# A change to a kernel

A Trainium2 kernel in Tile. Each change is traced through the code before it is run; then its result is given, and at the end why.

## The inputs

From the reference program:

~~~python
kernel_name = 'mk_adaln_ffn_d2_seqx_r4_dd6d52'
~~~

The reference program's inputs, by name, type and shape:

~~~text
x: float32 [128, 64, 1024]
cond_128: float32 [128, 128]
fside_S_0: float32 [64]
L0_cond_W0: float32 [128, 128]
L0_cond_b0: float32 [128]
L0_cond_W1: float32 [128, 128]
L0_cond_b1: float32 [128]
L0_cond_W2: float32 [128, 8]
L0_cond_b2: float32 [8]
L0_cond_weight: float32 [8, 64, 64, 1]
L0_cond_bias_k: float32 [8, 64]
L0_ffn_A: float32 [1024, 128]
L0_ffn_B: float32 [1024, 128]
L0_ffn_bias: float32 [1024]
L1_cond_weight: float32 [64, 16, 9]
L1_cond_c_weight: float32 [64, 128]
L1_ffn_W_up: float32 [1024, 1024]
L1_ffn_gate_w: float32 [4, 1024]
L1_ffn_expert_bias: float32 [4]
L1_ffn_lora_A: float32 [4, 8, 1024]
L1_ffn_lora_B: float32 [4, 1024, 8]
~~~

## The kernel

This version passes the check below.

~~~python
from contextlib import ExitStack
import numpy as np
import concourse.bass as bass
import concourse.tile as tile
from concourse import mybir
from concourse.masks import make_identity
from concourse._compat import with_exitstack
F32 = mybir.dt.float32
AF = mybir.ActivationFunctionType
ALU = mybir.AluOpType
AX = mybir.AxisListType
PSUM = bass.MemoryType.PSUM
P = 128
NB, CH, L = 128, 64, 1024
NPAIR = NB // 2
GP = 2
NG = NPAIR // GP
NC = L // P
Q = 8
GC = 16
NGC = CH // GC
BG = 2 * NGC
PAD = 4
E, R = 4, 8
ER = E * R
GL = E + ER
COLS = ((0, 340), (340, 342), (682, 342))
NX = 3
NBD = 3
FIRST = 4
PK = tuple(np.cumsum([0, P, P, 1, 1, P, 8, 8, CH, CH, E]).tolist())
@with_exitstack
def block(ctx: ExitStack, tc: tile.TileContext, a: dict, out: bass.AP):
    nc = tc.nc
    const = ctx.enter_context(tc.tile_pool(name="const", bufs=1))
    xpool = ctx.enter_context(tc.tile_pool(name="xpool", bufs=7))
    xtp = ctx.enter_context(tc.tile_pool(name="xtp", bufs=4))
    ps = ctx.enter_context(tc.tile_pool(name="ps", bufs=4, space=PSUM))
    psb = ctx.enter_context(tc.tile_pool(name="psb", bufs=1, space=PSUM))
    ps1 = ctx.enter_context(tc.tile_pool(name="ps1", bufs=1, space=PSUM))
    xbp = ctx.enter_context(tc.tile_pool(name="xbp", bufs=2))
    x1d = ctx.enter_context(tc.tile_pool(name="x1d", bufs=NX, space=bass.MemoryType.DRAM))
    bcp = ctx.enter_context(tc.tile_pool(name="bcp", bufs=3))
    z0p = ctx.enter_context(tc.tile_pool(name="z0p", bufs=2))
    cvp = ctx.enter_context(tc.tile_pool(name="cvp", bufs=1))
    ytp = ctx.enter_context(tc.tile_pool(name="ytp", bufs=2))
    sp = ctx.enter_context(tc.tile_pool(name="sp", bufs=2))
    dram = ctx.enter_context(tc.tile_pool(name="dram", bufs=1, space=bass.MemoryType.DRAM))
    ET = mybir.EngineType
    ctx.enter_context(tc.manual_schedule(engines={ET.PE, ET.Pool, ET.SP, ET.Activation, ET.DVE}))
    def bank(name):
        return ps.tile([P, 512], F32, tag="bank", name=name)
    def loaded(name, shape, src=None, pool=const, eng=nc.sync):
        t = pool.tile(shape, F32, tag=name, name=name)
        eng.dma_start(t, a[name] if src is None else src)
        return t
    ident = const.tile([P, P], F32, name="ident")
    make_identity(nc, ident)
    xs, xts, bds, bcs = {}, {}, {}, {}
    def load_x(pr, eng=nc.gpsimd):
        xts[pr] = xtp.tile([P, NC, P], F32, tag="xt", name=f"xt{pr}")
        xs[pr] = xpool.tile([P, L], F32, tag="x", name=f"x{pr}")
        eng.dma_start(xts[pr], a["xt"][pr])
        eng.dma_start(xs[pr], a["x"][pr])
    BD = []
    for i in range(NBD):
        t = const.tile([P, GP, 2, CH], F32, name=f"bd{i}")
        nc.vector.memset(t, 0.0)
        BD.append(t)
    pk = const.tile([P, PK[-1]], F32, name="pk")
    nc.sync.dma_start(pk[:, : PK[4]], a["pk"][:, : PK[4]])
    nc.sync.dma_start(pk[:, PK[4] :], a["pk"][:, PK[4] :])
    condT, w0, b0, b1, w1, w2, b2, cwT, fs, ebias = (pk[:, f:t] for f, t in zip(PK, PK[1:]))
    warm = const.tile([P, 1], F32, name="warm")
    nc.vector.memset(warm, 0.0)
    nc.scalar.activation(warm, warm, AF.Gelu)
    bk = loaded("bias_k", [8, CH])
    bt = loaded("B", [P, NC, P])
    load_x(0, nc.sync)
    at = loaded("AT", [P, L])
    wk = loaded("wk", [P, 8, 2, CH], eng=nc.scalar)
    fbias = loaded("ffn_bias", [P, L], a["ffn_bias"].unsqueeze(0).partition_broadcast(P), eng=nc.scalar)
    wups = []
    def load_wup(k, eng):
        first, n = COLS[k]
        cols = slice(first + GL if k else 0, first + GL + n)
        wups.append(const.tile([P, NC, cols.stop - cols.start], F32, name=f"wup{k}"))
        eng.dma_start(wups[k], a["wup"][:, :, cols])
    X = []
    for i in range(NX):
        t = cvp.tile([P, BG, P + 1], F32, tag=f"X{i}", name=f"X{i}")
        nc.gpsimd.memset(t[0 : P // 2, :, 0:1], 0.0)
        nc.gpsimd.memset(t[P // 2 : P, :, P : P + 1], 0.0)
        X.append(t)
    att = const.tile([P, 4, 32], F32, name="att")
    nc.gpsimd.memset(att, 0.0)
    ones = const.tile([P, P], F32, name="ones")
    nc.gpsimd.memset(ones, 1.0)
    rank = const.tile([P, E], F32, name="rank")
    for e in range(E):
        nc.gpsimd.memset(rank[:, e : e + 1], float(E - e))
    sel = const.tile([P, FIRST, CH, 2], F32, name="sel")
    nc.vector.tensor_copy(
        sel,
        ident[:, : 2 * FIRST].rearrange("p (t b) -> p t b", b=2).unsqueeze(2).to_broadcast([P, FIRST, CH, 2]),
    )
    aggd = dram.tile([NB, CH, CH], F32, name="aggd")
    smalld = dram.tile([NB, 2, CH], F32, name="smalld")
    def load_cond(g):
        if g * GP >= FIRST:
            bds[g] = BD[g % NBD]
            for b in range(2):
                nc.sync.dma_start(
                    bds[g].rearrange("(r two) t b o -> two r t b o", two=2)[b, :, :, b, :],
                    aggd.rearrange("(t two) r o -> two r t o", two=2)[b, :, g * GP : (g + 1) * GP],
                )
        bcs[g] = bcp.tile([P, GP, 2, 2, CH], F32, tag="bc", name=f"bc{g}")
        nc.sync.dma_start(
            bcs[g].rearrange("p t b k o -> p (t b k o)"),
            smalld[2 * g * GP : 2 * (g + 1) * GP]
            .rearrange("b k o -> (b k o)")
            .unsqueeze(0)
            .partition_broadcast(P),
        )
    def mlp(w, h, b, name):
        p = bank(f"p{name}")
        nc.tensor.matmul(p[:, :NB], w, h, start=True, stop=True)
        o = const.tile([P, NB], F32, tag=name, name=name)
        nc.scalar.activation(o, p[:, :NB], AF.Gelu, bias=b)
        return o
    def condition():
        h = mlp(w1, mlp(w0, condT, b0, "h0"), b1, "h1")
        p = bank("plogit")
        nc.tensor.matmul(p[:, :8], h, w2, start=True, stop=True)
        lg = const.tile([P, 8], F32, name="lg0")
        nc.vector.tensor_tensor(lg, p[:, :8], b2, ALU.add)
        nmx = const.tile([P, 1], F32, name="nmx")
        nc.vector.tensor_reduce(nmx, lg, AX.X, ALU.max, negate=True)
        ex = const.tile([P, 8], F32, name="ex")
        nc.scalar.activation(ex, lg, AF.Exp, bias=nmx)
        sm = const.tile([P, 1], F32, name="sm")
        nc.vector.tensor_reduce(sm, ex, AX.X, ALU.add)
        rs = const.tile([P, 1], F32, name="rs")
        nc.vector.reciprocal(rs, sm)
        nc.vector.tensor_scalar(att[:, :, :8], ex.unsqueeze(1).to_broadcast([P, 4, 8]), rs, None, ALU.mult)
    def turn_att():
        p = bank("pattT")
        nc.tensor.transpose(p[:, :P], att.rearrange("p j k -> p (j k)"), ident)
        nc.scalar.copy(attT, p[:, :P])
    bred = const.tile([P, P], F32, name="bred")
    def b_sums():
        p = bank("pbsum")
        nc.tensor.matmul(p[:8, :P], ones[:, :8], bred, start=True, stop=True)
        nc.tensor.matmul(p[:, P : P + 1], bred, ones[:, :1], start=True, stop=True)
        nc.scalar.copy(bs8, p[:8, :P])
        nc.scalar.copy(bsum, p[:, P : P + 1])
    attx, bdx, mv = {}, {}, {}
    def own_att(pr):
        p = bank(f"pattx{pr}")
        nc.tensor.matmul(p[:, :8], sel[:, pr].rearrange("p o b -> p (o b)"), att[:, 0, :8], start=True, stop=True)
        attx[pr] = const.tile([P, 8], F32, name=f"attx{pr}")
        nc.vector.tensor_copy(attx[pr], p[:, :8])
    def own_bias(pr):
        mv[pr] = const.tile([8, 2, CH], F32, name=f"mv{pr}")
        for b in range(2):
            nc.scalar.activation(mv[pr][:, b], bk, AF.Copy, scale=attT[:8, 2 * pr + b : 2 * pr + b + 1])
    def own_bd(pr):
        bdx[pr] = const.tile([P, 2, CH], F32, name=f"bdx{pr}")
        for k in range(8):
            w = attx[pr][:, k : k + 1]
            if k == 0:
                nc.vector.tensor_scalar(bdx[pr], wk[:, k], w, None, ALU.mult)
            else:
                nc.vector.scalar_tensor_tensor(bdx[pr], wk[:, k], w, bdx[pr], ALU.mult, ALU.add)
    bs8 = const.tile([8, P], F32, name="bs8")
    attT = const.tile([P, NB], F32, name="attT")
    bsum = const.tile([P, 1], F32, name="bsum")
    def condition_rest():
        p = bank("psmall")
        nc.tensor.matmul(p[:, :CH], attT[:8, :], bk, start=True, stop=True)
        nc.tensor.matmul(p[:, CH : 2 * CH], condT, cwT, start=True, stop=True)
        small = const.tile([NB, 2, CH], F32, name="small")
        nc.scalar.copy(small[:, 0], p[:, :CH])
        nc.vector.tensor_tensor(small[:, 1], p[:, CH : 2 * CH], fs, ALU.add)
        return small
    def agg_all():
        agg = const.tile([NB, 4, 2, 512], F32, name="agg")
        for h in range(2):
            ps4 = [bank(f"pagg{h}_{j}") for j in range(4)]
            for j in range(4):
                rows = slice(32 * j, 32 * (j + 1))
                nc.tensor.matmul(ps4[j], attT[rows, :], wa[rows, h], start=True, stop=True)
            for j in range(4):
                if j % 2:
                    nc.scalar.copy(agg[:, j, h], ps4[j])
                else:
                    nc.vector.tensor_copy(agg[:, j, h], ps4[j])
        nc.sync.dma_start(aggd.rearrange("b i o -> b (i o)"), agg.rearrange("b j h n -> b (j h n)"))
    xbs, z0s, yts, opened = {}, {}, {}, {}
    def layer0_in(pr):
        xt = xts.pop(pr)
        pxb = bank(f"pxb{pr}")
        for c in range(NC):
            nc.tensor.matmul(pxb[:, :P], xt[:, c, :], bt[:, c, :], start=(c == 0), stop=(c == NC - 1))
        xb = xbp.tile([P, P], F32, tag="xb", name=f"xb{pr}")
        nc.scalar.copy(xb, pxb[:, :P])
        xbs[pr] = xb
    def layer0_mix(pr):
        g, t = pr // GP, pr % GP
        own = pr < FIRST
        pz = bank(f"pz{pr}")
        bd = bdx[pr] if own else bds[g][:, t]
        nc.tensor.matmul(pz[:, :P], xbs.pop(pr), bd.rearrange("p b o -> p (b o)"), start=True, stop=not own)
        z0 = z0p.tile([P, P], F32, tag="z0", name=f"z0_{pr}")
        to = z0.rearrange("k (o b) -> k b o", b=2)
        pzv = pz[:, :P].rearrange("k (b o) -> k b o", b=2)
        if own:
            nc.tensor.matmul(pz[:, :P], bs8, mv[pr].rearrange("k b o -> k (b o)"), start=False, stop=True)
            nc.scalar.copy(to, pzv)
        else:
            nc.vector.scalar_tensor_tensor(to, bcs[g][:, t, :, 0, :], bsum, pzv, ALU.mult, ALU.add)
        z0s[pr] = z0
    def layer0_out(pr, cond=None):
        x, z0 = xs[pr], z0s.pop(pr)
        xt = X[pr % NX]
        d = x1d.tile([Q, P, P], F32, tag="x1d", name=f"x1d{pr}")
        dv = d.rearrange("q (c g) m -> (q c) g m", g=BG)
        h = P // 2
        for hf in range(2):
            cols = slice(hf * 512, (hf + 1) * 512)
            qs = slice(hf * Q // 2, (hf + 1) * Q // 2)
            pd = bank(f"pd{pr}_{hf}")
            nc.tensor.matmul(pd, z0, at[:, cols], start=True, stop=True)
            nc.vector.tensor_tensor(x[:, cols], pd, x[:, cols], ALU.add)
            nc.sync.dma_start(
                d[qs].rearrange("q r m -> r q m"), x[:, cols].rearrange("r (q m) -> r q m", m=P)
            )
        if cond is not None:
            nc.sync.dma_start(smalld, cond)
        nc.sync.dma_start(xt[h:, :, :P], dv[:h])
        nc.sync.dma_start(xt[:h, :, 1 : P + 1], dv[h:])
    def conv(pr, batches=(0, 1)):
        xt = X[pr % NX]
        if 0 in batches:
            yts[pr] = ytp.tile([P, Q, P], F32, tag="yt", name=f"yt{pr}")
        yt = yts[pr]
        for b in batches:
            pc = bank(f"pc{pr}_{b}")
            for g in range(NGC):
                for s in range(2):
                    nc.tensor.matmul(
                        pc[:, g * P : (g + 1) * P],
                        xt[:, 2 * g + b, s : s + P],
                        ws[:, g, s, :],
                        start=(s == 0),
                        stop=(s == 1),
                    )
            nc.vector.tensor_tensor(
                yt.rearrange("m q (o g two) -> m two g q o", two=2, g=NGC)[:, b],
                pc.rearrange("m (g q o) -> m g q o", g=NGC, q=Q),
                bcs[pr // GP][:, pr % GP, b, 1, :]
                .rearrange("m (g o) -> m g o", g=NGC)
                .unsqueeze(2)
                .to_broadcast([P, NGC, Q, GC]),
                ALU.add,
            )
    def ffn_bank(pr, k):
        x, yt = xs[pr], yts[pr]
        first, n = COLS[k]
        of = GL if k == 0 else 0
        if k == 0:
            opened[pr] = [
                psb.tile([P, 512], F32, tag="base0", name=f"pb0_{pr}"),
                psb.tile([P, 2, 512], F32, tag="base", name=f"pb{pr}"),
            ]
        pb = opened[pr][0] if k == 0 else opened[pr][1][:, k - 1]
        for c in range(NC):
            nc.tensor.matmul(
                pb[:, : of + n], yt[:, c, :], wups[k][:, c], start=(c == 0), stop=(c == NC - 1 and k == 0)
            )
        if k:
            return
        lg = sp.tile([P, E], F32, tag="lg", name=f"lg{pr}")
        nc.vector.tensor_tensor(lg, pb[:, :E], ebias, ALU.add)
        mx = sp.tile([P, 1], F32, tag="mx", name=f"mx{pr}")
        nc.vector.tensor_reduce(mx, lg, AX.X, ALU.max)
        sc = sp.tile([P, E], F32, tag="sc", name=f"sc{pr}")
        nc.vector.scalar_tensor_tensor(sc, lg, mx, rank, ALU.is_equal, ALU.mult)
        ms = sp.tile([P, 1], F32, tag="ms", name=f"ms{pr}")
        nc.vector.tensor_reduce(ms, sc, AX.X, ALU.max)
        oh = sp.tile([P, E], F32, tag="oh", name=f"oh{pr}")
        nc.vector.tensor_scalar(oh, sc, ms, None, ALU.is_equal)
        zm = sp.tile([P, 3, E, R], F32, tag="zm", name=f"zm{pr}")
        for j in range(3):
            nc.vector.tensor_tensor(
                zm[:, j],
                pb[:, E:GL].rearrange("p (e r) -> p e r", e=E),
                oh.unsqueeze(2).to_broadcast([P, E, R]),
                ALU.mult,
            )
        nc.vector.tensor_tensor(x[:, :n], pb[:, GL : GL + n], x[:, :n], ALU.add)
        opened[pr].append(zm)
    def ffn_turn(pr):
        zm = opened[pr].pop()
        pzt = ps1.tile([3 * ER, P], F32, tag="zt", name=f"pzt{pr}")
        nc.tensor.transpose(pzt, zm.rearrange("p k e r -> p (k e r)"), ident)
        zt = sp.tile([3 * ER, P], F32, tag="zts", name=f"zt{pr}")
        nc.scalar.copy(zt, pzt)
        opened[pr].append(zt)
    def ffn_out(pr):
        x = xs.pop(pr)
        _, pb, zt = opened.pop(pr)
        del yts[pr]
        pl = bank(f"pl{pr}")
        for k, (first, n) in enumerate(COLS):
            rows = slice(k * ER, (k + 1) * ER)
            to = pb[:, k - 1, :n] if k else pl[:, :n]
            nc.tensor.matmul(to, zt[rows, :], lb[rows, :n], start=(k == 0), stop=True)
        n = COLS[0][1]
        nc.vector.tensor_tensor(x[:, :n], pl[:, :n], x[:, :n], ALU.add)
        xv = x[:, n:].rearrange("p (k c) -> p k c", k=2)
        nc.vector.tensor_tensor(xv, pb[:, :, : COLS[1][1]], xv, ALU.add)
        nc.sync.dma_start(out[pr], x)
    def add_fbias(pr, eng):
        eng.tensor_tensor(xs[pr], xs[pr], fbias, ALU.add)
    condition()
    nc.vector.tensor_reduce(bred, bt.rearrange("p c k -> p k c"), AX.X, ALU.add)
    ws = loaded("ws", [P, NGC, 2, P], eng=nc.scalar)
    own_att(0)
    turn_att()
    own_bias(0)
    layer0_in(0)
    b_sums()
    own_bd(0)
    add_fbias(0, nc.vector)
    layer0_mix(0)
    load_wup(0, nc.scalar)
    small = condition_rest()
    layer0_out(0, small)
    load_cond(0)
    load_wup(1, nc.sync)
    load_x(1, nc.sync)
    load_wup(2, nc.sync)
    lb = loaded("lb", [3 * ER, COLS[1][1]])
    for pr in range(1, FIRST):
        own_att(pr)
        own_bias(pr)
        own_bd(pr)
    add_fbias(1, nc.gpsimd)
    load_x(2)
    load_x(3)
    wa = loaded("wa", [P, 2, 512], eng=nc.gpsimd)
    conv(0)
    for pr in range(NPAIR):
        ahead, more = pr + 2, pr + 1 < NPAIR
        if pr + 4 < NPAIR:
            load_x(pr + 4)
        if pr % GP == 0 and pr + GP < NPAIR and pr:
            load_cond(pr // GP + 1)
        if ahead < NPAIR:
            add_fbias(ahead, nc.gpsimd)
        ffn_bank(pr, 0)
        if pr == 0:
            layer0_in(1)
            layer0_mix(1)
            layer0_out(1)
            load_cond(1)
        ffn_bank(pr, 1)
        ffn_turn(pr)
        ffn_bank(pr, 2)
        ffn_out(pr)
        if pr == 1:
            agg_all()
        if ahead < NPAIR:
            layer0_in(ahead)
        if more:
            conv(pr + 1, (0,))
        if ahead < NPAIR:
            layer0_mix(ahead)
        if more:
            conv(pr + 1, (1,))
        if ahead < NPAIR:
            layer0_out(ahead)
def _by_rows(v):
    v = v.reshape(2, NGC, GC, *v.shape[2:])
    return np.moveaxis(v, (2, 1, 0), (0, 1, 2)).reshape(P, *v.shape[3:])
def _by_channel(w, axis):
    return np.take(w, np.arange(CH).reshape(NGC, GC).T.ravel(), axis)
def _phased(w):
    return w.reshape(*w.shape[:-1], P, Q).swapaxes(-1, -2).reshape(w.shape)
def _rows(w):
    n = w.shape[0]
    return _phased(w).T.reshape(Q, P, n).transpose(1, 0, 2)
def _banks(w):
    n = COLS[1][1]
    return np.concatenate([np.pad(w[:, f : f + k], ((0, 0), (0, n - k))) for f, k in COLS])
def _taps(w):
    ws = np.zeros((Q, GC, NGC, 2, Q, GC), w.dtype)
    for g in range(NGC):
        own = w[g * GC : (g + 1) * GC]
        for s in range(2):
            for p in range(Q):
                for q in range(Q):
                    k = Q * s + p - q
                    if 0 <= k < w.shape[2]:
                        ws[p, :, g, s, q, :] = own[:, :, k].T
    return ws.reshape(P, NGC, 2, P)
def kernel(**inputs):
    import concourse.bacc as bacc
    from concourse.bass_utils import run_bass_kernel_spmd
    i = {k: np.asarray(v) for k, v in inputs.items()}
    x = _phased(np.stack([_by_rows(i["x"][2 * t : 2 * t + 2]) for t in range(NPAIR)]))
    w = _by_channel(_by_channel(i["L0_cond_weight"][..., 0], 1), 2).transpose(2, 0, 1)[..., None]
    lora_a = i["L1_ffn_lora_A"].reshape(ER, L)
    arrays = {
        "x": x,
        "xt": x.reshape(NPAIR, P, NC, P).transpose(0, 3, 2, 1),
        "pk": np.concatenate(
            [
                i["cond_128"].T,
                i["L0_cond_W0"],
                i["L0_cond_b0"][:, None],
                i["L0_cond_b1"][:, None],
                i["L0_cond_W1"],
                i["L0_cond_W2"],
                np.tile(i["L0_cond_b2"], (P, 1)),
                i["L1_cond_c_weight"].T,
                np.tile(i["fside_S_0"], (P, 1)),
                np.tile(i["L1_ffn_expert_bias"], (P, 1)),
            ],
            1,
        ),
        "wk": np.stack(
            [np.pad(w, ((0, 0),) * 3 + ((b, 1 - b),)) for b in range(2)], 1
        ).reshape(P, 8, CH, 2).swapaxes(2, 3),
        "wa": np.pad(
            w[..., 0].swapaxes(0, 1).reshape(8, 4, 1024).swapaxes(0, 1), ((0, 0), (0, 24), (0, 0))
        ).reshape(P, 2, 512),
        "bias_k": _by_channel(i["L0_cond_bias_k"], 1),
        "AT": _phased(i["L0_ffn_A"].T),
        "B": _rows(i["L0_ffn_B"].T),
        "ffn_bias": _phased(i["L0_ffn_bias"]),
        "ws": _taps(i["L1_cond_weight"]),
        "wup": np.concatenate(
            [_rows(np.concatenate([i["L1_ffn_gate_w"], lora_a])), _phased(_rows(i["L1_ffn_W_up"]))], -1
        ),
        "lb": _banks(_phased(i["L1_ffn_lora_B"].transpose(0, 2, 1).reshape(ER, L))),
    }
    arrays = {k: np.ascontiguousarray(v) for k, v in arrays.items()}
    nc = bacc.Bacc("TRN2", target_bir_lowering=False, num_devices=1)
    aps = {
        k: nc.dram_tensor(f"in_{k}", v.shape, mybir.dt.from_np(v.dtype), kind="ExternalInput").ap()
        for k, v in arrays.items()
    }
    out = nc.dram_tensor("out", (NPAIR, P, L), F32, kind="ExternalOutput").ap()
    with tile.TileContext(nc) as tc:
        block(tc, aps, out)
    r = run_bass_kernel_spmd(nc, [{f"in_{k}": v for k, v in arrays.items()}], core_ids=[0])
    got = r.results[0]["out"].reshape(NPAIR, GC, NGC, 2, Q, P)
    return np.ascontiguousarray(got.transpose(0, 3, 2, 1, 5, 4)).reshape(NB, CH, L)
~~~

## The check

Each version is built for the chip and then run in the instruction-level simulator with its race detector on. The run must end, and the outputs must be finite and agree with the reference within bounds. A version can fail by a data race, a semaphore race, a deadlock, NaN or inf, wrong values, a read of memory that it has not written, or a refusal by the build. The simulator fills memory that was never written with NaN and refuses most reads of bytes that still belong to an earlier tile. Tile gives a tile its slot at its first write; tiles of one tag take their slots in the order in which the code first writes them, while other ready work may be reordered; a deadlock over slots is found when the kernel is built. The race detector takes semaphore waits and drains, with what follows from them, as order. Queue order serves between TensorE's matmuls and transposes, except in the row-tile case below; on another engine it does not order a compute instruction's write after an earlier compute instruction's read, whatever the distance. It also counts as data races, when nothing orders them, two engines on one PSUM bank and 32-partition quadrant, reads included; two matmuls from different row tiles of one tiling mode into one bank and quadrant; and two Pool instructions in which different Q7 cores both read or both write the same 16 partitions, the cores being counted from each operand's start partition. A wait on an engine's compute instruction covers its earlier compute instructions. Most reads of SBUF or PSUM bytes last written under another tensor's name are refused, padding included.

## Change 1, to the kernel above

~~~diff
--- before.py
+++ after.py
@@ -24,20 +24,21 @@
 E, R = 4, 8
 ER = E * R
 GL = E + ER
-COLS = ((0, 340), (340, 342), (682, 342))
+HC = NC // 2
+N = 512
+GT = 64
 NX = 3
 NBD = 3
-FIRST = 4
+FIRST = 6
 PK = tuple(np.cumsum([0, P, P, 1, 1, P, 8, 8, CH, CH, E]).tolist())
 @with_exitstack
 def block(ctx: ExitStack, tc: tile.TileContext, a: dict, out: bass.AP):
     nc = tc.nc
     const = ctx.enter_context(tc.tile_pool(name="const", bufs=1))
-    xpool = ctx.enter_context(tc.tile_pool(name="xpool", bufs=7))
-    xtp = ctx.enter_context(tc.tile_pool(name="xtp", bufs=4))
+    xpool = ctx.enter_context(tc.tile_pool(name="xpool", bufs=8))
+    xtp = ctx.enter_context(tc.tile_pool(name="xtp", bufs=3))
     ps = ctx.enter_context(tc.tile_pool(name="ps", bufs=4, space=PSUM))
     psb = ctx.enter_context(tc.tile_pool(name="psb", bufs=1, space=PSUM))
-    ps1 = ctx.enter_context(tc.tile_pool(name="ps1", bufs=1, space=PSUM))
     xbp = ctx.enter_context(tc.tile_pool(name="xbp", bufs=2))
     x1d = ctx.enter_context(tc.tile_pool(name="x1d", bufs=NX, space=bass.MemoryType.DRAM))
     bcp = ctx.enter_context(tc.tile_pool(name="bcp", bufs=3))
@@ -45,6 +46,8 @@
     cvp = ctx.enter_context(tc.tile_pool(name="cvp", bufs=1))
     ytp = ctx.enter_context(tc.tile_pool(name="ytp", bufs=2))
     sp = ctx.enter_context(tc.tile_pool(name="sp", bufs=2))
+    sums = ctx.enter_context(tc.tile_pool(name="sums", bufs=1))
+    tmp = ctx.enter_context(tc.tile_pool(name="tmp", bufs=1))
     dram = ctx.enter_context(tc.tile_pool(name="dram", bufs=1, space=bass.MemoryType.DRAM))
     ET = mybir.EngineType
     ctx.enter_context(tc.manual_schedule(engines={ET.PE, ET.Pool, ET.SP, ET.Activation, ET.DVE}))
@@ -80,12 +83,20 @@
     at = loaded("AT", [P, L])
     wk = loaded("wk", [P, 8, 2, CH], eng=nc.scalar)
     fbias = loaded("ffn_bias", [P, L], a["ffn_bias"].unsqueeze(0).partition_broadcast(P), eng=nc.scalar)
-    wups = []
-    def load_wup(k, eng):
-        first, n = COLS[k]
-        cols = slice(first + GL if k else 0, first + GL + n)
-        wups.append(const.tile([P, NC, cols.stop - cols.start], F32, name=f"wup{k}"))
-        eng.dma_start(wups[k], a["wup"][:, :, cols])
+    W = {}
+    def load_w(name, eng):
+        pool = tmp if name == "12" else const
+        W[name] = pool.tile([P, HC, N], F32, tag="tmp" if name == "12" else f"w{name}", name=f"w{name}")
+        eng.dma_start(W[name], a[f"w{name}"])
+    def w_sums():
+        for name, x, y, op in (
+            ("T1", "12", "11", ALU.subtract),
+            ("T2", "22", "T1", ALU.subtract),
+            ("T3", "22", "12", ALU.subtract),
+            ("-T4", "21", "T2", ALU.subtract),
+        ):
+            W[name] = const.tile([P, HC, N], F32, name=f"w{name}")
+            nc.vector.tensor_tensor(W[name], W[x], W[y], op)
     X = []
     for i in range(NX):
         t = cvp.tile([P, BG, P + 1], F32, tag=f"X{i}", name=f"X{i}")
@@ -104,6 +115,8 @@
         sel,
         ident[:, : 2 * FIRST].rearrange("p (t b) -> p t b", b=2).unsqueeze(2).to_broadcast([P, FIRST, CH, 2]),
     )
+    fold = const.tile([P, GL], F32, name="fold")
+    nc.vector.tensor_tensor(fold, ident[:, :GL], ident[:, GT : GT + GL], ALU.add)
     aggd = dram.tile([NB, CH, CH], F32, name="aggd")
     smalld = dram.tile([NB, 2, CH], F32, name="smalld")
     def load_cond(g):
@@ -184,18 +197,20 @@
         nc.vector.tensor_tensor(small[:, 1], p[:, CH : 2 * CH], fs, ALU.add)
         return small
     def agg_all():
-        agg = const.tile([NB, 4, 2, 512], F32, name="agg")
         for h in range(2):
+            agg = tmp.tile([NB, 4, 512], F32, tag="tmp", name=f"agg{h}")
             ps4 = [bank(f"pagg{h}_{j}") for j in range(4)]
             for j in range(4):
                 rows = slice(32 * j, 32 * (j + 1))
                 nc.tensor.matmul(ps4[j], attT[rows, :], wa[rows, h], start=True, stop=True)
             for j in range(4):
                 if j % 2:
-                    nc.scalar.copy(agg[:, j, h], ps4[j])
+                    nc.scalar.copy(agg[:, j], ps4[j])
                 else:
-                    nc.vector.tensor_copy(agg[:, j, h], ps4[j])
-        nc.sync.dma_start(aggd.rearrange("b i o -> b (i o)"), agg.rearrange("b j h n -> b (j h n)"))
+                    nc.vector.tensor_copy(agg[:, j], ps4[j])
+            nc.sync.dma_start(
+                aggd.rearrange("b i o -> b (i o)").rearrange("b (j h n) -> h b j n", j=4, h=2)[h], agg
+            )
     xbs, z0s, yts, opened = {}, {}, {}, {}
     def layer0_in(pr):
         xt = xts.pop(pr)
@@ -241,9 +256,9 @@
         nc.sync.dma_start(xt[:h, :, 1 : P + 1], dv[h:])
     def conv(pr, batches=(0, 1)):
         xt = X[pr % NX]
-        if 0 in batches:
-            yts[pr] = ytp.tile([P, Q, P], F32, tag="yt", name=f"yt{pr}")
-        yt = yts[pr]
+        if pr % 2 == 0 and 0 in batches:
+            yts[pr // 2] = ytp.tile([P, Q, 2, P], F32, tag="yt", name=f"yt{pr // 2}")
+        yt = yts[pr // 2][:, :, pr % 2]
         for b in batches:
             pc = bank(f"pc{pr}_{b}")
             for g in range(NGC):
@@ -264,65 +279,119 @@
                 .to_broadcast([P, NGC, Q, GC]),
                 ALU.add,
             )
-    def ffn_bank(pr, k):
-        x, yt = xs[pr], yts[pr]
-        first, n = COLS[k]
-        of = GL if k == 0 else 0
-        if k == 0:
-            opened[pr] = [
-                psb.tile([P, 512], F32, tag="base0", name=f"pb0_{pr}"),
-                psb.tile([P, 2, 512], F32, tag="base", name=f"pb{pr}"),
-            ]
-        pb = opened[pr][0] if k == 0 else opened[pr][1][:, k - 1]
+    def product(to, yt, w, first=True):
+        for c in range(HC):
+            nc.tensor.matmul(
+                to, yt[:, c], w[:, c], start=first and c == 0, stop=c == HC - 1, skip_group_check=not first
+            )
+    def halves(d):
+        yt = yts[d]
+        return [[yt[:, h * HC : (h + 1) * HC, t] for h in range(2)] for t in range(2)]
+    def ffn_a(d):
+        opened[d] = [psb.tile([P, N], F32, tag=f"pb{i}", name=f"pb{i}_{d}") for i in range(4)]
+        product(opened[d][0], halves(d)[0][0], W["11"])
+        v = sums.tile([P, N], F32, tag="v", name=f"v{d}")
+        nc.scalar.copy(v, opened[d][0])
+        return v
+    def ffn_sums(d):
+        (a0, a1), (b0, b1) = halves(d)
+        s = [sums.tile([P, HC, P], F32, tag=f"s{i}", name=f"s{i}_{d}") for i in range(4)]
+        nc.gpsimd.tensor_tensor(s[0], b0, b1, ALU.add)
+        nc.gpsimd.tensor_tensor(s[1], s[0], a0, ALU.subtract)
+        nc.gpsimd.tensor_tensor(s[2], a0, b0, ALU.subtract)
+        nc.gpsimd.tensor_tensor(s[3], a1, s[1], ALU.subtract)
+        return s
+    def gate_in(d):
+        yt = yts[d]
+        pg = bank(f"pg{d}")
         for c in range(NC):
+            rows = slice(c % 2 * GT, (c % 2 + 1) * GT)
             nc.tensor.matmul(
-                pb[:, : of + n], yt[:, c, :], wups[k][:, c], start=(c == 0), stop=(c == NC - 1 and k == 0)
+                pg[rows, : 2 * P],
+                gl[:, c, :],
+                yt[:, c].rearrange("p t r -> p (t r)"),
+                start=c < 2,
+                stop=c >= NC - 2,
             )
-        if k:
-            return
-        lg = sp.tile([P, E], F32, tag="lg", name=f"lg{pr}")
-        nc.vector.tensor_tensor(lg, pb[:, :E], ebias, ALU.add)
-        mx = sp.tile([P, 1], F32, tag="mx", name=f"mx{pr}")
+        zg = sp.tile([P, 2, P], F32, tag="zg", name=f"zg{d}")
+        nc.scalar.copy(zg.rearrange("p t r -> p (t r)"), pg[:, : 2 * P])
+        return zg
+    def gate(d, zg):
+        pt = bank(f"pgt{d}")
+        for t in range(2):
+            nc.tensor.matmul(pt[:, t * GL : (t + 1) * GL], zg[:, t], fold, start=True, stop=True)
+        pv = pt[:, : 2 * GL].rearrange("p (t c) -> p t c", t=2)
+        lg = sp.tile([P, 2, E], F32, tag="lg", name=f"lg{d}")
+        nc.vector.tensor_tensor(lg, pv[:, :, :E], ebias.unsqueeze(1).to_broadcast([P, 2, E]), ALU.add)
+        mx = sp.tile([P, 2], F32, tag="mx", name=f"mx{d}")
         nc.vector.tensor_reduce(mx, lg, AX.X, ALU.max)
-        sc = sp.tile([P, E], F32, tag="sc", name=f"sc{pr}")
-        nc.vector.scalar_tensor_tensor(sc, lg, mx, rank, ALU.is_equal, ALU.mult)
-        ms = sp.tile([P, 1], F32, tag="ms", name=f"ms{pr}")
+        sc = sp.tile([P, 2, E], F32, tag="sc", name=f"sc{d}")
+        nc.vector.tensor_tensor(sc, lg, mx.unsqueeze(2).to_broadcast([P, 2, E]), ALU.is_equal)
+        nc.vector.tensor_tensor(sc, sc, rank.unsqueeze(1).to_broadcast([P, 2, E]), ALU.mult)
+        ms = sp.tile([P, 2], F32, tag="ms", name=f"ms{d}")
         nc.vector.tensor_reduce(ms, sc, AX.X, ALU.max)
-        oh = sp.tile([P, E], F32, tag="oh", name=f"oh{pr}")
-        nc.vector.tensor_scalar(oh, sc, ms, None, ALU.is_equal)
-        zm = sp.tile([P, 3, E, R], F32, tag="zm", name=f"zm{pr}")
-        for j in range(3):
+        oh = sp.tile([P, 2, E], F32, tag="oh", name=f"oh{d}")
+        nc.vector.tensor_tensor(oh, sc, ms.unsqueeze(2).to_broadcast([P, 2, E]), ALU.is_equal)
+        zm = sp.tile([P, 2, 2, E, R], F32, tag="zm", name=f"zm{d}")
+        for h in range(2):
             nc.vector.tensor_tensor(
-                zm[:, j],
-                pb[:, E:GL].rearrange("p (e r) -> p e r", e=E),
-                oh.unsqueeze(2).to_broadcast([P, E, R]),
+                zm[:, :, h],
+                pv[:, :, E:].rearrange("p t (e r) -> p t e r", e=E),
+                oh.unsqueeze(3).to_broadcast([P, 2, E, R]),
                 ALU.mult,
             )
-        nc.vector.tensor_tensor(x[:, :n], pb[:, GL : GL + n], x[:, :n], ALU.add)
-        opened[pr].append(zm)
-    def ffn_turn(pr):
-        zm = opened[pr].pop()
-        pzt = ps1.tile([3 * ER, P], F32, tag="zt", name=f"pzt{pr}")
-        nc.tensor.transpose(pzt, zm.rearrange("p k e r -> p (k e r)"), ident)
-        zt = sp.tile([3 * ER, P], F32, tag="zts", name=f"zt{pr}")
-        nc.scalar.copy(zt, pzt)
-        opened[pr].append(zt)
-    def ffn_out(pr):
-        x = xs.pop(pr)
-        _, pb, zt = opened.pop(pr)
-        del yts[pr]
-        pl = bank(f"pl{pr}")
-        for k, (first, n) in enumerate(COLS):
-            rows = slice(k * ER, (k + 1) * ER)
-            to = pb[:, k - 1, :n] if k else pl[:, :n]
-            nc.tensor.matmul(to, zt[rows, :], lb[rows, :n], start=(k == 0), stop=True)
-        n = COLS[0][1]
-        nc.vector.tensor_tensor(x[:, :n], pl[:, :n], x[:, :n], ALU.add)
-        xv = x[:, n:].rearrange("p (k c) -> p k c", k=2)
-        nc.vector.tensor_tensor(xv, pb[:, :, : COLS[1][1]], xv, ALU.add)
-        nc.sync.dma_start(out[pr], x)
+        return zm
+    def turn(d, zm):
+        p = bank(f"pzt{d}")
+        nc.tensor.transpose(p[:, :P], zm.rearrange("p t h e r -> p (t h e r)"), ident)
+        zt = sp.tile([P, P], F32, tag="zt", name=f"zt{d}")
+        nc.scalar.copy(zt, p[:, :P])
+        return zt
+    def ffn(d, v, s):
+        (a0, a1), (b0, b1) = halves(d)
+        p = opened.pop(d)
+        xa, xb = xs.pop(2 * d), xs.pop(2 * d + 1)
+        lo, hi = slice(0, N), slice(N, L)
+        zg = gate_in(d)
+        product(p[0], a1, W["21"], False)
+        product(p[1], s[1], W["T2"])
+        u2 = sums.tile([P, N], F32, tag="u2", name=f"u2_{d}")
+        nc.vector.tensor_tensor(u2, p[1], v, ALU.add)
+        zm = gate(d, zg)
+        product(p[2], s[2], W["T3"])
+        u3 = sums.tile([P, N], F32, tag="u3", name=f"u3_{d}")
+        nc.vector.tensor_tensor(u3, p[2], u2, ALU.add)
+        nc.gpsimd.tensor_tensor(xa[:, hi], xa[:, hi], u2, ALU.add)
+        nc.gpsimd.tensor_tensor(xb[:, lo], xb[:, lo], u2, ALU.add)
+        nc.gpsimd.tensor_tensor(xb[:, hi], xb[:, hi], u3, ALU.add)
+        zt = turn(d, zm)
+        product(p[3], s[0], W["T1"])
+        nc.vector.tensor_tensor(xb[:, hi], p[3], xb[:, hi], ALU.add)
+        product(p[2], b1, W["-T4"], False)
+        product(p[3], s[3], W["22"], False)
+        del yts[d]
+        last = bank(f"pl{d}")
+        for j, to in enumerate((p[0], p[3], p[2], last)):
+            rows = slice(j * ER, (j + 1) * ER)
+            nc.tensor.matmul(to, zt[rows, :], lb[rows, :], start=j == 3, stop=True, skip_group_check=j < 3)
+        for x, cols, part in ((xa, lo, p[0]), (xa, hi, p[3]), (xb, lo, p[2]), (xb, hi, last)):
+            nc.vector.tensor_tensor(x[:, cols], part, x[:, cols], ALU.add)
+            if part is p[3]:
+                nc.sync.dma_start(out[2 * d], xa)
+        nc.sync.dma_start(out[2 * d + 1], xb)
     def add_fbias(pr, eng):
         eng.tensor_tensor(xs[pr], xs[pr], fbias, ALU.add)
+    def layer0(pr, conved=None):
+        if pr < NPAIR:
+            layer0_in(pr)
+        if conved is not None:
+            conv(conved, (0,))
+        if pr < NPAIR:
+            layer0_mix(pr)
+        if conved is not None:
+            conv(conved, (1,))
+        if pr < NPAIR:
+            layer0_out(pr)
     condition()
     nc.vector.tensor_reduce(bred, bt.rearrange("p c k -> p k c"), AX.X, ALU.add)
     ws = loaded("ws", [P, NGC, 2, P], eng=nc.scalar)
@@ -334,53 +403,53 @@
     own_bd(0)
     add_fbias(0, nc.vector)
     layer0_mix(0)
-    load_wup(0, nc.scalar)
+    load_w("11", nc.scalar)
     small = condition_rest()
     layer0_out(0, small)
     load_cond(0)
-    load_wup(1, nc.sync)
     load_x(1, nc.sync)
-    load_wup(2, nc.sync)
-    lb = loaded("lb", [3 * ER, COLS[1][1]])
+    load_w("21", nc.sync)
+    load_x(2, nc.sync)
+    gl = loaded("gl", [P, NC, GT])
+    load_w("22", nc.sync)
+    load_w("12", nc.sync)
+    lb = loaded("lb", [P, N])
     for pr in range(1, FIRST):
         own_att(pr)
         own_bias(pr)
         own_bd(pr)
     add_fbias(1, nc.gpsimd)
-    load_x(2)
+    add_fbias(2, nc.gpsimd)
     load_x(3)
+    add_fbias(3, nc.gpsimd)
+    conv(0)
+    v = ffn_a(0)
+    layer0(1)
+    load_cond(1)
+    layer0(2)
+    conv(1)
+    layer0(3)
+    w_sums()
+    load_x(4)
+    load_x(5)
     wa = loaded("wa", [P, 2, 512], eng=nc.gpsimd)
-    conv(0)
-    for pr in range(NPAIR):
-        ahead, more = pr + 2, pr + 1 < NPAIR
-        if pr + 4 < NPAIR:
-            load_x(pr + 4)
-        if pr % GP == 0 and pr + GP < NPAIR and pr:
-            load_cond(pr // GP + 1)
-        if ahead < NPAIR:
-            add_fbias(ahead, nc.gpsimd)
-        ffn_bank(pr, 0)
-        if pr == 0:
-            layer0_in(1)
-            layer0_mix(1)
-            layer0_out(1)
-            load_cond(1)
-        ffn_bank(pr, 1)
-        ffn_turn(pr)
-        ffn_bank(pr, 2)
-        ffn_out(pr)
-        if pr == 1:
+    for d in range(NPAIR // 2):
+        pairs = [pr for pr in (2 * d + 4, 2 * d + 5) if pr < NPAIR]
+        if d:
+            v = ffn_a(d)
+        s = ffn_sums(d)
+        if pairs:
+            load_cond(d + 2)
+        for pr in pairs:
+            if pr + 2 < NPAIR:
+                load_x(pr + 2)
+            add_fbias(pr, nc.gpsimd)
+        ffn(d, v, s)
+        if d == 0:
             agg_all()
-        if ahead < NPAIR:
-            layer0_in(ahead)
-        if more:
-            conv(pr + 1, (0,))
-        if ahead < NPAIR:
-            layer0_mix(ahead)
-        if more:
-            conv(pr + 1, (1,))
-        if ahead < NPAIR:
-            layer0_out(ahead)
+        for t in range(2):
+            if 2 * d + 2 < NPAIR:
+                layer0(2 * d + 4 + t, 2 * d + 2 + t)
 def _by_rows(v):
     v = v.reshape(2, NGC, GC, *v.shape[2:])
     return np.moveaxis(v, (2, 1, 0), (0, 1, 2)).reshape(P, *v.shape[3:])
@@ -391,9 +460,6 @@
 def _rows(w):
     n = w.shape[0]
     return _phased(w).T.reshape(Q, P, n).transpose(1, 0, 2)
-def _banks(w):
-    n = COLS[1][1]
-    return np.concatenate([np.pad(w[:, f : f + k], ((0, 0), (0, n - k))) for f, k in COLS])
 def _taps(w):
     ws = np.zeros((Q, GC, NGC, 2, Q, GC), w.dtype)
     for g in range(NGC):
@@ -411,6 +477,8 @@
     i = {k: np.asarray(v) for k, v in inputs.items()}
     x = _phased(np.stack([_by_rows(i["x"][2 * t : 2 * t + 2]) for t in range(NPAIR)]))
     w = _by_channel(_by_channel(i["L0_cond_weight"][..., 0], 1), 2).transpose(2, 0, 1)[..., None]
+    wup = _phased(_rows(i["L1_ffn_W_up"]))
+    lora_b = _phased(i["L1_ffn_lora_B"].transpose(0, 2, 1).reshape(ER, L))
     lora_a = i["L1_ffn_lora_A"].reshape(ER, L)
     arrays = {
         "x": x,
@@ -441,10 +509,13 @@
         "B": _rows(i["L0_ffn_B"].T),
         "ffn_bias": _phased(i["L0_ffn_bias"]),
         "ws": _taps(i["L1_cond_weight"]),
-        "wup": np.concatenate(
-            [_rows(np.concatenate([i["L1_ffn_gate_w"], lora_a])), _phased(_rows(i["L1_ffn_W_up"]))], -1
-        ),
-        "lb": _banks(_phased(i["L1_ffn_lora_B"].transpose(0, 2, 1).reshape(ER, L))),
+        "gl": np.pad(_rows(np.concatenate([i["L1_ffn_gate_w"], lora_a])), ((0, 0), (0, 0), (0, GT - GL))),
+        **{
+            f"w{h + 1}{k + 1}": wup[:, h * HC : (h + 1) * HC, k * N : (k + 1) * N]
+            for h in range(2)
+            for k in range(2)
+        },
+        "lb": np.concatenate([lora_b[:, :N], lora_b[:, N:]] * 2),
     }
     arrays = {k: np.ascontiguousarray(v) for k, v in arrays.items()}
     nc = bacc.Bacc("TRN2", target_bir_lowering=False, num_devices=1)
~~~

### Trace

1. Hunks in order.
- Constants: `COLS` goes; `HC=4`, `N=512`, `GT=64` arrive; `FIRST` 4→6 (`sel`, `attx`, `mv`, `bdx`).
- Pools: `xpool` 7→8, `xtp` 4→3, `ps1` removed, `sums` and `tmp` added with `bufs=1`.
- Weights: `load_w` and `w_sums` make seven const tiles and one `tmp` tile. `fold` is new.
- `agg_all`: two halves in tag `tmp`.
- `conv`: `yt` becomes `[P, Q, 2, P]`, one per two pairs.
- FFN: `product`, `ffn_a`, `ffn_sums`, `gate_in`, `gate`, `turn`, `ffn`; banks `pb0`..`pb3`.
- `layer0` and the main loop are rewritten; host arrays `gl`, `w11`..`w22`, `lb` change.

2. Is the algebra right? With S1=b0+b1, S2=S1−a0, S3=a0−b0, S4=a1−S2 and T1=W12−W11, T2=W22−T1, T3=W22−W12, −T4=W21−T2, the code forms: xa lo = p[0] = a0·W11 + a1·W21; xa hi = u2 + p[3], where u2 = S2·T2 + a0·W11 and p[3] = S1·T1 + S4·W22; xb lo = u2 + S3·T3 − b1·T4; xb hi = u3 + S1·T1. These are the four Winograd outputs. `zm` is ordered (t h e r) and `lb` repeats lo, hi, so j=0..3 match p[0], p[3], p[2], `last`. The values agree.

3. Do the written-bits survive? `product(..., False)` sends no start into p[0], p[2], p[3]; each bank had its own start over all 128 partitions, and nothing else starts there during that `d`. The Trainium skill's PSUM page says a matmul without `first_mm` adds where the bit is set, and that a synchronised mid-group read is allowed. The lora matmuls use row tiles 0, 32, 64, 96 into four different banks. This holds.

4. Is `gate_in` legal? Even c writes partitions 0–63 and odd c 64–127 of one bank, with K=128 for both: column tiles in separate quadrants, each started once (`c < 2`). Rows 36–63 are zero from the padded `gl`. `fold` reads `ident[:, 64:100]`, inside 128. `gate` has one PSUM input per vector instruction and at most three free dimensions. All of it is legal.

5. PSUM: `ps` 4 banks plus `pb0`..`pb3` make 8, exactly the memory.

6. Ring indices. Pairs 0..5 use `bdx`; `load_cond(3)`, the first that reads `aggd`, comes at d=1, after `agg_all` at d=0. X: `layer0(4, 2)` reads X[2] in conv(2) and writes X[1], last read by conv(1). `bc3` takes the slot of `bc0`, finished by then. No conflict.

7. Does `xtp` with 3 slots suffice? At d=0, xt4 and xt5 are loaded ahead of the loop; `load_x(6)` takes the third slot. `load_x(7)` needs xt4's slot, freed by `layer0_in(4)`, which stands after `ffn(0)` on PE. `load_x(7)` is on the Pool queue ahead of `nc.gpsimd.tensor_tensor(xb[:, hi], xb[:, hi], u3, ALU.add)`. If Pool is held to code order, the vector add of p[3] waits for that Pool add, `product(p[3], s[3], W["22"], False)` waits for the vector read, and `layer0_in(4)` waits behind it on PE: a cycle. The call `tc.manual_schedule(engines={...ET.Pool...})` suggests code order, but its body is not printed; if ready work may pass the blocked load, the cycle opens. This is a serious possible deadlock.

8. SBUF space, in unpadded bytes per partition. Const:
- ident 512, bd 3072, pk 2136, warm 4, bias_k 256: 5980.
- B, AT, wk, ffn_bias at 4096: 22364.
- seven weight tiles at 4·512·4 = 8192: 79708.
- att 512, ones 512, rank 16, sel 3072, fold 144: 83964.
- h0, h1 1024; lg0, nmx, ex, sm, rs 76: 85064.
- bred, bs8, attT 1536, bsum 4: 86604.
- attx 192, mv 3072, bdx 3072, small 512: 93452.
- ws 4096, gl 2048, lb 2048, wa 4096: 105740.

Other pools:
- xpool 32768, xtp 12288, xbp 1024, bcp 6144, z0p 1024, X 3·4128 = 12384, ytp 2·8192 = 16384: 82016, running 187756.
- sp 2·(32+8+32+8+32+512+1024+512) = 4320: 192076.
- sums 3·2048 + 4·2048 = 14336: 206412.
- tmp 8192: 214604.

9. What is the limit? The Trainium skill's SBUF page gives 224 KiB active minus the 16 KiB descriptor scratch, about 208 KiB, that is 212992. The sum exceeds it by 1612 bytes before any padding. Could some tiles share? Const tiles without a tag must be distinct by name, since the three live `bd{i}` tiles sit in a `bufs=1` pool; all pools stay open under `ctx` to the end. `agg0`, `agg1` and `w12` already share the one `tmp` slot. Nothing printed recovers 1612 bytes, and small tiles padded to 32 bytes add a few hundred more.

10. Weighing. Arithmetic, PSUM and ring indices hold. Two places fail: the space total, over the documented usable size, and the `xtp` slot cycle, which depends on how strictly Pool keeps code order. Both would come out at build; the space fault depends on no schedule, so it ranks first. The remaining doubt is the exact usable size, and should 214604 bytes fit, the slot cycle is next. The forecast is a refusal for lack of SBUF.

Verdict before the run: the build refuses it (chance of passing: 17 in 100).

### Result

The version was refused by the build.

~~~text
ValueError: Not enough space for pool "tmp" with 8 kb per partition, max_allocated=0 in MemoryType.SB. There was 6 kb per partition left
  Pool allocated at kernel.py:50
  line 528, in kernel: block(tc, aps, out)
~~~

## Trying a fix

Step 9 found it: "tmp" wants 8 kb, 6 kb remain, matching about 208 KiB less the 206412 of the other pools, roughly 6 kb. About 2 kb must go; `wa` can take `wk`'s equal 4096-byte slot, dead after `own_bd(5)`. Step 7's `xtp` cycle also needs `load_x(7)` moved behind `layer0_in(4)`.

~~~diff
--- before.py
+++ after.py
@@ -433,5 +433,6 @@
     load_x(4)
     load_x(5)
-    wa = loaded("wa", [P, 2, 512], eng=nc.gpsimd)
+    wa = const.tile([P, 2, 512], F32, tag="wk", name="wa")
+    nc.gpsimd.dma_start(wa, a["wa"])
     for d in range(NPAIR // 2):
         pairs = [pr for pr in (2 * d + 4, 2 * d + 5) if pr < NPAIR]
@@ -442,5 +443,5 @@
             load_cond(d + 2)
         for pr in pairs:
-            if pr + 2 < NPAIR:
+            if pr % 2 == 0 and pr + 2 < NPAIR:
                 load_x(pr + 2)
             add_fbias(pr, nc.gpsimd)
@@ -451,4 +452,6 @@
             if 2 * d + 2 < NPAIR:
                 layer0(2 * d + 4 + t, 2 * d + 2 + t)
+            if t == 0 and 2 * d + 7 < NPAIR:
+                load_x(2 * d + 7)
 def _by_rows(v):
     v = v.reshape(2, NGC, GC, *v.shape[2:])
~~~

Sharing frees 4096 bytes, so about 10 kb should remain for the 8 kb of "tmp"; the total falls to 210508 before padding. The `wa` load waits only for `own_bd(5)`, which needs no later Pool work. The odd pair's load now follows the `layer0_in` that frees its `xt` slot, and eight `x` slots still suffice. The risk left is a fault in the new product or gate code that the refusal hid, such as a race or a group check. Chance of passing: 77 in 100.

The patched version passed the check.

The run confirms that the shared slot lets the pools fit, and that the version with both edits passes; it was not run on a chip. The moved load was not tested alone, so the cycle is unproven. The `wa` load does not wait "only for `own_bd(5)`": held to code order, Pool also issues it behind `load_x(5)`. The patch cures the space fault. It gives up the early load of the odd pair; that pair's load could also stand right after `ffn(d, v, s)`.

## Why change 1 failed

A pool needs its whole size at once, and tiles of one tag share slots of the largest size. The usable size, about 208 KiB per partition, comes from the Trainium skill's SBUF page. Before the change, three up-projection tiles stood where seven resident weight tiles now stand, and no `sums` or `tmp` pool was open. Padding small tiles to 32 bytes costs about 276 more bytes.

On a chip. The build refuses this version, so no program exists and nothing reaches a chip.

The trace in hindsight. Steps 8 and 9 decided it, and their sum holds. Step 9's "Nothing printed recovers 1612 bytes" is false: `wk` and `wa` are equal in size, and the last use of `wk` precedes the load of `wa`.

The result settles the doubt of step 10 about the usable size: the space left fits 208 KiB.

The `xtp` cycle of step 7 was never run. It rests on how strictly `tc.manual_schedule` holds Pool to code order, and its body is not printed. The patched version does not have the cycle: `load_x(2 * d + 7)` stands after the layer 0 work that frees its slot and behind the Pool adds of `ffn`.

To carry over. When a change adds several large resident tiles and a pool to an SBUF that is already nearly full, add up every pool in bytes against the usable size, and look for tiles whose uses do not overlap and can share a slot; a shared slot takes the size of the larger tile, so tiles of similar size waste least.
